# A change to a kernel

A Trainium2 kernel in Tile for eight cores. Each change is traced through the code before it is run; then its result is given, and at the end why.

## The inputs

From the reference program:

~~~python
kernel_name = 'mk_decoder_postln_d1_seqx_r4_f30bfd'
~~~

The reference program's inputs, by name, type and shape, before any split over the cores:

~~~text
x: bfloat16 [4, 512, 256]
ctx_1024: bfloat16 [4, 64, 256]
L0_attn_w_q: bfloat16 [256, 256]
L0_attn_w_k: bfloat16 [256, 256]
L0_attn_w_v: bfloat16 [256, 256]
L0_attn_w_o: bfloat16 [256, 256]
L0_xattn_wq: bfloat16 [256, 256]
L0_xattn_bq: bfloat16 [256]
L0_xattn_wk: bfloat16 [256, 256]
L0_xattn_bk: bfloat16 [256]
L0_xattn_wv: bfloat16 [256, 256]
L0_xattn_bv: bfloat16 [256]
L0_xattn_wo: bfloat16 [256, 256]
L0_xattn_bo: bfloat16 [256]
L0_ffn_router_w: bfloat16 [8, 256]
L0_ffn_w1: bfloat16 [8, 1024, 256]
L0_ffn_w2: bfloat16 [8, 256, 1024]
~~~

## The kernel

This version passes the check below.

~~~python
import concourse.bass as bass
import concourse.tile as tile
from concourse import mybir
from concourse.libnrt import PhysicalAddress, fabric_of
from concourse.masks import make_identity
BF = mybir.dt.bfloat16
F32 = mybir.dt.float32
I32 = mybir.dt.int32
ALU = mybir.AluOpType
ACT = mybir.ActivationFunctionType
AX = mybir.AxisListType
ET = mybir.EngineType
EIGHT = ("core_a", "core_b", "hbm")
FOUR = ("core_a", "core_b")
def input_shard_spec():
    return {
        "x": (FOUR, None, None),
        "ctx_1024": (FOUR, None, None),
        "L0_ffn_w1": (EIGHT, None, None),
        "L0_ffn_w2": (EIGHT, None, None),
    }
def kernel(tc, ins, outs):
    nc = tc.nc
    out = outs[0]
    x, ctx = ins["x"], ins["ctx_1024"]
    half = nc.sync.partition_id() % 2
    V, A, G, PE = nc.vector, nc.scalar, nc.gpsimd, nc.tensor
    with tc.tile_pool(name="w", bufs=1) as W, tc.tile_pool(name="s", bufs=2) as S, tc.tile_pool(name="e", bufs=12) as E, \
            tc.tile_pool(name="h", bufs=6) as H, tc.tile_pool(name="p", bufs=1, space=bass.MemoryType.PSUM) as P:
        def psS():
            return P.tile([128, 1024], F32, name="ps_s", tag="s", bufs=2)
        def psM(dt=F32):
            return P.tile([128, 512 if dt == F32 else 1024], dt, name="ps_m", tag="m", bufs=2)
        def psO(dt=F32):
            return P.tile([128, 512 if dt == F32 else 1024], dt, name="ps_o", tag="o", bufs=1)
        def psA():
            return P.tile([128, 512], F32, name="ps_a", tag="a", bufs=1)
        def psL(dt=F32):
            return P.tile([128, 1024 if dt == F32 else 2048], dt, name="ps_l", tag="s", bufs=2)
        xin = W.tile([128, 4, 256], BF, name="xin")
        xown = W.tile([128, 2, 256], BF, name="xown")
        sw = W.tile([128, 4, 2, 256], BF, name="sw")
        xw = W.tile([128, 4, 2, 256], BF, name="xw")
        w1n = W.tile([128, 8, 256], BF, name="w1n")
        w2n = W.tile([128, 2, 1024], BF, name="w2n")
        ctxn = W.tile([64, 256], BF, name="ctxn")
        rwn = W.tile([8, 256], BF, name="rwn")
        bqk = W.tile([128, 2, 2], BF, name="bqk")
        bv = W.tile([1, 256], BF, name="bv")
        bo = W.tile([1, 256], BF, name="bo")
        def ldw(eng, dst, i, n):
            eng.dma_start(out=dst[:, i], in_=ins[n].rearrange("(c p) d -> p c d", p=128))
        ldw(A, sw, 1, "L0_attn_w_k")
        ldw(A, sw, 0, "L0_attn_w_q")
        for i in range(2):
            nc.sync.dma_start(out=xin[:, 2 * i:2 * i + 2, :], in_=x[0, 256 * i:256 * i + 256, :].rearrange("(c p) d -> p c d", p=128))
        A.preload_act_table_set("natural_log_exp_and_others")
        A.dma_start(out=w1n[:], in_=ins["L0_ffn_w1"][0].rearrange("(c p) d -> p c d", p=128))
        nc.sync.dma_start(out=w2n[:], in_=ins["L0_ffn_w2"][0].rearrange("(c p) d -> p c d", p=128))
        ldw(nc.sync, sw, 2, "L0_attn_w_v")
        ldw(nc.sync, sw, 3, "L0_attn_w_o")
        nc.sync.dma_start(out=xown[:], in_=x[0, bass.ds(half * 256, 256), :].rearrange("(c p) d -> p c d", p=128))
        nc.sync.dma_start(out=ctxn[:], in_=ctx[0])
        for i, n in ((1, "k"), (2, "v"), (0, "q"), (3, "o")):
            nc.sync.dma_start(out=xw[:, i], in_=ins["L0_xattn_w" + n].rearrange("(c p) d -> p c d", p=128))
        for i, n in enumerate(("q", "k")):
            nc.sync.dma_start(out=bqk[:, i], in_=ins["L0_xattn_b" + n].rearrange("(c p) -> p c", p=128))
        nc.sync.dma_start(out=bv[:], in_=ins["L0_xattn_bv"].rearrange("(o d) -> o d", o=1))
        nc.sync.dma_start(out=bo[:], in_=ins["L0_xattn_bo"].rearrange("(o d) -> o d", o=1))
        nc.sync.dma_start(out=rwn[:], in_=ins["L0_ffn_router_w"][:, :])
        kc = W.tile([1, 4], I32, name="kc")
        for i, v in enumerate((1, 128, 2, 8)):
            V.memset(kc[:, i:i + 1], v)
        junk = W.tile([128, 512], BF, name="junk")
        V.memset(junk[:], 0.0)
        def warm(ps, n, lhsT, rhs):
            for _ in range(n):
                PE.matmul(ps, lhsT, rhs, start=True, stop=True)
        ident = W.tile([128, 128], BF, name="ident")
        make_identity(nc, ident[:])
        pi = W.tile([128, 1], I32, name="pi")
        G.iota(pi[:], pattern=[[0, 1]], base=0, channel_multiplier=1)
        cg = W.tile([128, 8], F32, name="cg")
        G.iota(cg[:], pattern=[[1, 8]], base=0, channel_multiplier=0, allow_small_or_imprecise_dtypes=True)
        pg = W.tile([128, 1], I32, name="pg")
        V.tensor_scalar(pg[:], pi[:], 4, None, op0=ALU.logical_shift_right)
        pgf = W.tile([128, 1], F32, name="pgf")
        V.tensor_copy(pgf[:], pg[:])
        rowm = W.tile([128, 8], F32, name="rowm")
        V.tensor_scalar(rowm[:], cg[:], pgf[:], None, op0=ALU.is_equal)
        par1 = W.tile([128, 1], I32, name="par1")
        V.tensor_scalar(par1[:], pg[:], 1, None, op0=ALU.bitwise_and)
        msk = W.tile([128, 2], F32, name="msk")
        V.tensor_copy(msk[:, 1:2], par1[:])
        V.tensor_scalar(msk[:, 0:1], par1[:], -1.0, 1.0, op0=ALU.mult, op1=ALU.add)
        shift = W.tile([128, 1], F32, name="shift")
        G.memset(shift[:], -76.0)
        nhalf = W.tile([128, 1], F32, name="nhalf")
        G.memset(nhalf[:], -0.5)
        epst = W.tile([128, 1], F32, name="epst")
        G.memset(epst[:], 1e-5)
        va = W.tile([128, 4, 16, 17], BF, name="va")
        G.memset(va[:, :, :, 16:17], 1.0)
        ones = W.tile([128, 128], BF, name="ones")
        G.memset(ones[:], 1.0)
        v2b = W.tile([128, 8, 2, 17], BF, name="v2b")
        G.memset(v2b[:], 0.0)
        G.memset(v2b[0:64, :, 0, 16:17], 1.0)
        G.memset(v2b[64:128, :, 1, 16:17], 1.0)
        ebase = W.tile([128, 8], F32, name="ebase")
        G.memset(ebase[:], 2.718281828459045)
        tri = W.tile([128, 128], F32, name="tri")
        G.iota(tri[:], pattern=[[1, 128]], base=0, channel_multiplier=-1, allow_small_or_imprecise_dtypes=True)
        ups = W.tile([128, 128], BF, name="ups")
        G.tensor_scalar(ups[:], tri[:], 0.0, None, op0=ALU.is_gt)
        iof = W.tile([128, 128], F32, name="iof")
        G.iota(iof[:], pattern=[[1, 128]], base=1, channel_multiplier=0, allow_small_or_imprecise_dtypes=True)
        io1 = W.tile([128, 128], BF, name="io1")
        G.tensor_copy(io1[:], iof[:])
        NY, NH = 3, 3
        yS = [W.tile([128, 2, 128], BF, name=f"yS{i}") for i in range(NY)]
        for i in range(NY):
            G.memset(yS[i][:], 0.0)
        xT = W.tile([128, 2, 512], BF, name="xT")
        swT = W.tile([128, 4, 2, 256], BF, name="swT")
        kT = W.tile([128, 2, 2, 512], BF, name="kT")
        qs = W.tile([128, 2, 256], BF, name="qs")
        qz = W.tile([128, 2, 4, 256], BF, name="qz")
        V.memset(qz[:, 0].rearrange("p a b -> p (a b)"), 0.0)
        G.memset(qz[:, 1].rearrange("p a b -> p (a b)"), 0.0)
        rec = W.tile([128, 4, 16], F32, name="rec")
        ctxT = W.tile([128, 2, 64], BF, name="ctxT")
        rwT = W.tile([128, 2, 8], BF, name="rwT")
        k2T = W.tile([128, 2, 64], BF, name="k2T")
        k2b = W.tile([128, 2, 8, 64], BF, name="k2b")
        bqf = W.tile([128, 2, 2], F32, name="bqf")
        x2 = W.tile([128, 2, 256], BF, name="x2")
        Pm = W.tile([128, 2, 8, 128], BF, name="Pm")
        ws = W.tile([128, 2, 8], F32, name="ws")
        GT = W.tile([128, 2, 8, 128], BF, name="GT")
        xg = W.tile([128, 2, 8, 2, 128], BF, name="xg")
        wown = [W.tile([128, 2048], BF, name=f"wown{i}") for i in range(2)]
        wall = [W.tile([128, 8, 2048], BF, name=f"wall{i}") for i in range(2)]
        res = W.tile([128, 2, 256], BF, name="res")
        rall = [W.tile([128, 8, 256], BF, name=f"rall{t}") for t in range(2)]
        def transposes(ps, srcs, w=128):
            for i, s in enumerate(srcs):
                p = s.shape[0]
                PE.transpose(ps[:s.shape[1], i * w:i * w + p], s, ident[:p, :p])
        def swtr(i, copy):
            ps = psM(BF)
            transposes(ps, [sw[:, i, t, c * 128:(c + 1) * 128] for c in range(2) for t in range(2)])
            copy(swT[:, i].rearrange("p c d -> p (c d)"), ps[:, 0:512])
        def xtr(i, copy):
            ps = psL(BF)
            transposes(ps, [xin[:, 2 * i + t, c * 128:(c + 1) * 128] for c in range(2) for t in range(2)])
            copy(xT[:, :, i * 256:i * 256 + 256], ps[:, 0:512].rearrange("p (c q) -> p c q", c=2))
        pqs = {}
        def qproj(c):
            pqs[c] = pq = psO()
            for k in range(2):
                PE.matmul(pq[:, 0:256], swT[:, 0, k, c * 128:(c + 1) * 128], xT[:, k, bass.ds(qoff, 256)], start=k == 0, stop=k == 1)
            if c == 0:
                for j in range(2):
                    r = slice(32 * j, 32 * j + 32)
                    V.tensor_copy(qz[r, c, j, 0:128], pq[r, 0:128])
            V.tensor_copy(qs[:, c, :], pq[:, 0:256])
            for j in (2, 3) if c == 0 else range(4):
                r = slice(32 * j, 32 * j + 32)
                V.tensor_copy(qz[r, c, j, :], qs[r, c, :])
        def kproj(c):
            pk = psM()
            for k in range(2):
                PE.matmul(pk[:], swT[:, 1, k, c * 128:(c + 1) * 128], xT[:, k, :], start=k == 0, stop=k == 1)
            for par in range(2):
                if c:
                    V.tensor_scalar(kT[:, c, par, :], pk[:], msk[:, par:par + 1], None, op0=ALU.mult)
                else:
                    A.activation(kT[:, c, par, :], pk[:], ACT.Copy, scale=msk[:, par:par + 1])
        def qrest():
            for j in range(2):
                r = slice(32 * j, 32 * j + 32)
                V.tensor_copy(qz[r, 0, j, 128:256], qs[r, 0, 128:256])
        es = {}
        pos_ = {}
        def scores(i):
            t, c, par, jj = i >> 3, (i >> 2) & 1, (i >> 1) & 1, i & 1
            ps = psS()
            for kt in range(4):
                PE.matmul(ps[:, kt * 256:kt * 256 + 256].rearrange("p (j q) -> p j q", j=2), kT[:, c, par, kt * 128:(kt + 1) * 128],
                          qz[:, c, 2 * jj:2 * jj + 2, t * 128:(t + 1) * 128], start=True, stop=True)
            e = E.tile([128, 4, 2, 128], BF, name="e")
            A.activation(e[:].rearrange("p a b c -> p (a b c)"), ps[:], ACT.Exp, scale=0.25, bias=shift[:])
            es[i] = e
        def norm(po, a, t, kind, h0, n):
            v = po.rearrange("p (h d) -> p h d", d=17)
            r = rec[:, kind * 2 + t, h0:h0 + n]
            V.reciprocal(r, v[:, :, 16])
            V.tensor_tensor(a.rearrange("p (h d) -> p h d", d=16), v[:, :, 0:16], r.unsqueeze(2).to_broadcast([128, n, 16]), op=ALU.mult)
        at = [S.tile([128, 256], BF, name="at") for _ in range(2)]
        aT = [S.tile([128, 2, 128], BF, name="aT") for _ in range(2)]
        def av(i):
            t, c, par, jj = i >> 3, (i >> 2) & 1, (i >> 1) & 1, i & 1
            if i % 4 == 0:
                pos_[t, c] = psA()
            po = pos_[t, c]
            for j2 in range(2):
                h = 4 * jj + 2 * j2 + par
                for kt in range(4):
                    PE.matmul(po[:, h * 17:h * 17 + 17], es[i][:, kt, j2, :], va[:, kt, c * 8 + h, :], start=kt == 0, stop=kt == 3)
            if i % 4 == 3:
                norm(po[:, 0:136], at[t][:, c * 128:(c + 1) * 128], t, 0, c * 8, 8)
        def avT(t, c):
            pt = psO(BF)
            transposes(pt, [at[t][:, c * 128:(c + 1) * 128]])
            V.tensor_copy(aT[t][:, c, :], pt[:, 0:128])
        def ln(src, dst, on_act):
            st = S.tile([128, 6], F32, name="ln_st")
            V.bn_stats(st[:], src)
            mv = S.tile([128, 2], F32, name="ln_mv")
            V.bn_aggr(mv[:], st[:])
            rs = S.tile([128, 1], F32, name="ln_rs")
            if on_act:
                A.activation(rs[:], mv[:, 1:2], ACT.Ln, bias=epst[:])
                A.activation(rs[:], rs[:], ACT.Exp, scale=-0.5)
            else:
                V.tensor_scalar(rs[:], mv[:, 1:2], 1e-5, None, op0=ALU.add)
                G.tensor_tensor(rs[:], rs[:], nhalf[:], op=ALU.pow)
            V.tensor_scalar(dst, src, mv[:, 0:1], rs[:], op0=ALU.subtract, op1=ALU.mult)
        def chain(t, slow=False):
            pool = psL if t else psM
            late = psO if t else psM
            ps = pool()
            PE.matmul(ps[:, 0:256], ident[:], xown[:, t, :], start=True, stop=False)
            for k in range(2):
                PE.matmul(ps[:, 0:256], aT[t][:, k, :], swT[:, 3, k, :], start=False, stop=k == 1)
            x1 = S.tile([128, 256], BF, name="x1")
            if t and not slow:
                hot(8, aT[t][:, 0, :])
            ln(ps[:, 0:256], x1[:], slow or t == 1)
            yield
            pt = pool(BF)
            transposes(pt, [x1[:, 0:128], x1[:, 128:256]])
            x1T = S.tile([128, 2, 128], BF, name="x1T")
            V.tensor_copy(x1T[:].rearrange("p a b -> p (a b)"), pt[:, 0:256])
            yield
            pq = pool()
            for c in range(2):
                for k in range(2):
                    PE.matmul(pq[:, c * 128:c * 128 + 128], xw[:, 0, k, c * 128:(c + 1) * 128], x1T[:, k, :], start=k == 0, stop=k == 1)
            q2T = S.tile([128, 2, 128], BF, name="q2T")
            e2 = S.tile([128, 8, 128], BF, name="e2")
            e2s[t] = e2
            for c in range(2):
                V.tensor_scalar(q2T[:, c, :], pq[:, c * 128:c * 128 + 128], bqf[:, 0, c:c + 1], None, op0=ALU.add)
            yield
            for c in range(2):
                px = pool()
                if slow:
                    PE.matmul(px[:, 0:512], q2T[:, c, :], k2b[:, c].rearrange("p a b -> p (a b)"), start=True, stop=True)
                    pxv = px[:, 0:512].rearrange("p (h k) -> p h k", h=8)
                    mx = S.tile([128, 8], F32, name="mx")
                    V.tensor_reduce(mx[:], pxv, axis=AX.X, op=ALU.max)
                    d = S.tile([128, 8, 64], F32, name="d", bufs=1)
                    V.tensor_tensor(d[:], pxv, mx[:].unsqueeze(2).to_broadcast([128, 8, 64]), op=ALU.subtract)
                    ex = S.tile([128, 512], BF, name="ex", bufs=1)
                    A.activation(ex[:], d[:].rearrange("p a b -> p (a b)"), ACT.Exp, scale=0.25)
                    px = psO(BF)
                    transposes(px, [ex[:, j * 128:(j + 1) * 128] for j in range(4)])
                    V.tensor_copy(e2[:, c * 4:c * 4 + 4, :].rearrange("p a b -> p (a b)"), px[:, 0:512])
                    continue
                for j in range(4):
                    PE.matmul(px[:, j * 128:j * 128 + 128], k2b[:, c, 2 * j:2 * j + 2, :].rearrange("p a b -> p (a b)"), q2T[:, c, :], start=True, stop=True)
                A.activation(e2[:, c * 4:c * 4 + 4, :].rearrange("p a b -> p (a b)"), px[:, 0:512], ACT.Exp, scale=0.25)
            yield
            po = late()
            for cj in range(8):
                PE.matmul(po[:, cj * 34:cj * 34 + 34], e2[:, cj, :], v2b[:, cj].rearrange("p a b -> p (a b)"), start=True, stop=True)
            a2 = S.tile([128, 256], BF, name="a2")
            norm(po[:, 0:272], a2[:], t, 1, 0, 16)
            yield
            pt = late(BF)
            transposes(pt, [a2[:, 0:128], a2[:, 128:256]])
            a2T = S.tile([128, 2, 128], BF, name="a2T")
            V.tensor_copy(a2T[:].rearrange("p a b -> p (a b)"), pt[:, 0:256])
            yield
            ps = late()
            PE.matmul(ps[:, 0:256], ident[:], x1[:], start=True, stop=False)
            PE.matmul(ps[:, 0:256], ones[0:1, :], bo[:], start=False, stop=False)
            for k in range(2):
                PE.matmul(ps[:, 0:256], a2T[:, k, :], xw[:, 3, k, :], start=False, stop=k == 1)
            ln(ps[:, 0:256], x2[:, t, :], slow)
            yield
            pt = late(BF)
            transposes(pt, [x2[:, t, 0:128], x2[:, t, 128:256]])
            x2T = S.tile([128, 2, 128], BF, name="x2T")
            V.tensor_copy(x2T[:].rearrange("p a b -> p (a b)"), pt[:, 0:256])
            yield
            pr = late()
            for k in range(2):
                PE.matmul(pr[:, 0:8], x2T[:, k, :], rwT[:, k, :], start=k == 0, stop=k == 1)
            lg = S.tile([128, 8], F32, name="lg")
            V.tensor_copy(lg[:], pr[:, 0:8])
            m8 = S.tile([128, 8], F32, name="m8")
            V.max(m8[:], lg[:])
            cnt = S.tile([128, 8], BF, name="cnt")
            V.tensor_scalar(cnt[:], lg[:], m8[:, 1:2], None, op0=ALU.is_ge)
            yield
            pc = late()
            PE.matmul(pc[:, 0:8], ups[:], cnt[:], start=True, stop=True)
            PE.matmul(pc[:, 8:16], ones[:], cnt[:], start=True, stop=True)
            V.tensor_scalar(nreg[t][:], pc[0:1, 8:16], 1.0, None, op0=ALU.max)
            pos = S.tile([128, 8], F32, name="pos")
            V.scalar_tensor_tensor(pos[:], pc[:, 0:8], 1.0, cnt[:], op0=ALU.add, op1=ALU.mult)
            shapes(t)
            yield
            for e in range(8):
                V.tensor_scalar(Pm[:, t, e, :], io1[:], pos[:, e:e + 1], None, op0=ALU.is_equal)
                pd = psM()
                for k in range(2):
                    PE.matmul(pd[:, k * 128:k * 128 + 128].shape_from_register(SR[t, ET.PE][e]), x2[:, t, k * 128:(k + 1) * 128],
                              Pm[:, t, e, :].shape_from_register(SR[t, ET.PE][e]), start=k == 0, stop=True, skip_group_check=True)
                V.tensor_copy(xg[:, t, e, :, :].shape_from_register(SR[t, ET.DVE][e]), pd[:, 0:256].rearrange("p (k s) -> p k s", k=2).shape_from_register(SR[t, ET.DVE][e]))
                yield
            pe = S.tile([128, 8], F32, name="pe")
            zs = S.tile([128, 1], F32, name="zs")
            V.tensor_scalar(pe[:], lg[:], m8[:, 0:1], None, op0=ALU.subtract)
            if slow:
                A.activation(pe[:], pe[:], ACT.Exp)
            else:
                G.tensor_tensor(pe[:], ebase[:], pe[:], op=ALU.pow)
            V.tensor_reduce(zs[:], pe[:], axis=AX.X, op=ALU.add)
            V.reciprocal(zs[:], zs[:])
            wr = S.tile([128, 8], BF, name="wr")
            V.tensor_scalar(wr[:], pe[:], zs[:], None, op0=ALU.mult)
            pw = psO() if t else psM()
            for e in range(8):
                PE.matmul(pw[:, e:e + 1], Pm[:, t, e, :], wr[:, e:e + 1], start=True, stop=True)
            V.tensor_copy(ws[:, t, :], pw[:, 0:8])
            yield
            pt = psO(BF) if t else psM(BF)
            transposes(pt, [Pm[:, t, e, :] for e in range(8)])
            V.tensor_copy(GT[:, t].rearrange("p a b -> p (a b)"), pt[:, 0:1024])
            yield
        SR, e2s = {}, {}
        zb = W.tile([128, 1], F32, name="zb")
        zj = W.tile([128, 1], F32, name="zj")
        def shapes(t):
            why = "a tile has 128 tokens"
            for et, eng, d in ((ET.DVE, V, 2), (ET.PE, PE, 0), (ET.Activation, A, 3)):
                one, big, dim = KC[et][0], KC[et][0 if et == ET.PE else 1], KC[et][d]
                _, ns = nc.values_load_multi_w_load_instructions(nreg[t][0:1, :], engines=[et], min_val=0, max_val=128, skip_runtime_bounds_check_because=why)
                SR[t, et] = [eng.shape_register(8 * t + e) for e in range(8)]
                for g in range(2):
                    eng.move_shape(SR[t, et][g * 4:g * 4 + 4], [[(one, ns[g * 4 + i]), (big, dim), (one, one), (one, one)] for i in range(4)])
        KC = {}
        def consts():
            for et in (ET.PE, ET.Activation, ET.DVE):
                KC[et] = nc.values_load_multi_w_load_instructions(kc[0:1, :], engines=[et], min_val=1, max_val=256, skip_runtime_bounds_check_because="constants")[1]
        nreg = [W.tile([1, 8], I32, name=f"nreg{t}") for t in range(2)]
        def flipw(j, src):
            ps = psO(BF)
            transposes(ps, src)
            V.tensor_copy(wown[j // 2][:, j % 2 * 1024:(j % 2 + 1) * 1024], ps[:])
        def xprep():
            ps = psM(BF)
            for c in range(2):
                PE.transpose(ps[:, c * 64:c * 64 + 64], ctxn[:, c * 128:(c + 1) * 128], ident[0:64, 0:64])
                PE.transpose(ps[:, 128 + c * 8:136 + c * 8], rwn[:, c * 128:(c + 1) * 128], ident[0:8, 0:8])
            V.tensor_copy(ctxT[:].rearrange("p a b -> p (a b)"), ps[:, 0:128])
            V.tensor_copy(rwT[:].rearrange("p a b -> p (a b)"), ps[:, 128:144])
            G.tensor_copy(bqf[:], bqk[:])
            yield
            ps = psM()
            for c in range(2):
                for k in range(2):
                    PE.matmul(ps[:, c * 64:c * 64 + 64], xw[:, 1, k, c * 128:(c + 1) * 128], ctxT[:, k, :], start=k == 0, stop=k == 1)
                V.tensor_scalar(k2T[:, c, :], ps[:, c * 64:c * 64 + 64], bqf[:, 1, c:c + 1], None, op0=ALU.add)
                G.tensor_tensor(k2b[:, c], k2T[:, c, :].unsqueeze(1).to_broadcast([128, 8, 64]), rowm[:].unsqueeze(2).to_broadcast([128, 8, 64]), op=ALU.mult)
            yield
            ps = psM()
            for r in range(2):
                o = ps[r * 64:r * 64 + 64, 0:256]
                for k in range(2):
                    PE.matmul(o, ctxT[:, k, :], xw[:, 2, k, :], start=k == 0, stop=False)
                PE.matmul(o, ones[0:1, 0:64], bv[:], start=False, stop=True)
                pv = o.rearrange("p (s r d) -> p s r d", s=8, r=2)
                V.tensor_copy(v2b[r * 64:r * 64 + 64, :, r, 0:16], pv[:, :, r, :])
            yield
        def vprep():
            swtr(2, V.tensor_copy)
            yield
            for g in range(2):
                ps = psM()
                for i in range(2):
                    kt = 2 * g + i
                    for k in range(2):
                        PE.matmul(ps[:, i * 256:i * 256 + 256], xT[:, k, kt * 128:(kt + 1) * 128], swT[:, 2, k, :], start=k == 0, stop=k == 1)
                V.tensor_copy(va[:, 2 * g:2 * g + 2, :, 0:16], ps[:].rearrange("p (t h d) -> p t h d", t=2, d=16))
                yield
        def bcast(i):
            with tc.collective(replica_groups=[list(range(8))], shared_outs=[wall[i][:]], sems=1, stream=f"w{i}") as cc:
                (recv,) = cc.sems
                inc = cc.remote_dma_broadcast_einops(wall[i][:], wown[i][:], remote_sem=recv, repeat="R p f -> S p R f")
                cc.wait_inc(recv, inc, acquire=[wall[i][:]])
        step = lambda g, n=1: [next(g, None) for _ in range(n)]
        w1s = [[w1n[:, t, j * 128:(j + 1) * 128] for t in range(8)] for j in range(2)]
        w2s = [[w2n[:, c, h * 128:(h + 1) * 128] for h in range(j * 4, j * 4 + 4) for c in range(2)] for j in range(2)]
        vp, xp, ch = vprep(), xprep(), [chain(0), chain(1)]
        hot = lambda n, lhsT: warm(psS()[:, 0:256], n, lhsT, junk[:, 0:256])
        w1T = wall[0][:].rearrange("p e (k h) -> p e k h", k=2)
        w2T = wall[1][:].rearrange("p e (h d) -> p e h d", h=8)
        hTs = [W.tile([128, 8, 128], BF, name=f"hT{i}") for i in range(NH)]
        pys, yvs = {}, {}
        accs = []
        bad = W.tile([1, 1], I32, name="bad")
        def check_sums():
            ok = S.tile([128, 64], F32, name="ok")
            rv = rec[:].rearrange("p a b -> p (a b)")
            V.tensor_scalar(ok[:], rv, 1e-36, None, op0=ALU.is_ge)
            V.scalar_tensor_tensor(ok[:], rv, 1e33, ok[:], op0=ALU.is_le, op1=ALU.mult)
            om = S.tile([128, 1], BF, name="om")
            V.tensor_reduce(om[:], ok[:], axis=AX.X, op=ALU.min)
            pf = psM()
            PE.matmul(pf[0:1, 0:1], om[:], ones[:, 0:1], start=True, stop=True)
            V.tensor_scalar(bad[:], pf[0:1, 0:1], 127.5, None, op0=ALU.is_lt)
        def zero():
            V.scalar_tensor_tensor(zb[:], e2s[1][:, 7, 0:1], 0.0, e2s[0][:, 7, 0:1], op0=ALU.mult, op1=ALU.mult)
            A.activation(zj[:], zb[:], ACT.Gelu)
        def up(u):
            t, e = u >> 3, u & 7
            rp, ra = SR[t, ET.PE][e], SR[t, ET.Activation][e]
            ph = psS()
            phv = ph[:].rearrange("p (i s) -> p i s", i=8)
            for hc in range(8):
                for k in range(2):
                    PE.matmul(phv[:, hc].shape_from_register(rp), w1T[:, e, k, hc * 128:hc * 128 + 128], xg[:, t, e, k].shape_from_register(rp), start=k == 0, stop=k == 1)
            A.activation(hTs[u % NH][:].shape_from_register(ra), phv.shape_from_register(ra), ACT.Gelu, bias=zb[:])
        def down(u):
            t, e = u >> 3, u & 7
            rp, rv = SR[t, ET.PE][e], SR[t, ET.DVE][e]
            py = psM()
            pyv = py[:, 0:256].rearrange("p (c s) -> p c s", c=2)
            for hc in range(8):
                for c in range(2):
                    PE.matmul(pyv[:, c].shape_from_register(rp), w2T[:, e, hc, c * 128:c * 128 + 128], hTs[u % NH][:, hc].shape_from_register(rp),
                              start=(hc == 0 and c == 0), stop=hc == 7, skip_group_check=True)
            V.tensor_copy(yS[u % NY][:].shape_from_register(rv), pyv.shape_from_register(rv))
        def flip(u):
            t, e = u >> 3, u & 7
            pt = psM(BF)
            transposes(pt, [yS[u % NY][:, c, :] for c in range(2)])
            yv = S.tile([128, 256], BF, name="yv", bufs=3)
            V.tensor_scalar(yv[:], pt[:, 0:256], ws[:, t, e:e + 1], None, op0=ALU.mult)
            yvs[u] = yv
        def resid(t):
            PE.matmul(accs[t][:, 0:256], ident[:], x2[:, t, :], start=True, stop=False)
        def comb(u):
            t, e = u >> 3, u & 7
            PE.matmul(accs[t][:, 0:256], GT[:, t, e, :], yvs[u][:], start=False, stop=e == 7)
        ch0 = lambda n=1: step(ch[0], n)
        ch1 = lambda n=1: step(ch[1], n)
        with tc.manual_schedule(engines={ET.PE}):
            qoff = (nc.tensor.partition_id() % 2) * 256
            consts()
            warm(psS()[:, 0:512], 3, junk[:, 0:128], junk[:])
            swtr(1, V.tensor_copy)
            xtr(0, A.copy)
            xtr(1, V.tensor_copy)
            swtr(0, V.tensor_copy)
            qproj(0)
            kproj(0)
            scores(0)
            scores(1)
            kproj(1)
            qproj(1)
        qrest()
        for i in range(16):
            if i + 2 < 16:
                scores(i + 2)
            if i < 2:
                step(vp, 1 + i)
            if i in (1, 2, 4, 5):
                f = i - 1 if i < 3 else i - 2
                flipw(f, (w1s + w2s)[f])
                if f % 2:
                    bcast(f // 2)
            if i == 7:
                swtr(3, V.tensor_copy)
            if i in (8, 9, 10):
                step(xp)
            for k in {3: (0, 1), 14: (12, 13), 15: (14, 15)}.get(i, (i - 2,) if i >= 4 else ()):
                av(k)
                if k % 4 == 3:
                    avT(k >> 3, (k >> 2) & 1)
            if i in (9, 11, 12, 13, 14):
                ch0()
        ch1()
        ch0()
        ch1()
        ch0()
        ch1()
        ch1()
        zero()
        ch0()
        ch1()
        ch0()
        ch1()
        ch0()
        ch1()
        ch0(8)
        check_sums()
        up(0)
        up(1)
        ch1(3)
        ch0(2)
        accs.append(psA())
        resid(0)
        for u in range(0, 18):
            ch1({5: 1, 6: 2, 7: 2, 8: 3, 9: 1, 10: 1}.get(u, 0))
            if u + 2 < 16:
                up(u + 2)
            if u == 10:
                accs.append(psO())
                resid(1)
            if 0 <= u < 16:
                down(u)
            if 0 <= u - 1 < 16:
                flip(u - 1)
            if 0 <= u - 2 < 16:
                comb(u - 2)
            if u == 9:
                ln(accs[0][:, 0:256], res[:, 0, :], False)
        ln(accs[1][:, 0:256], res[:, 1, :], False)
        def slow_attention(t):
            for c in range(2):
                po = psA()
                for h in range(8):
                    ps = psS()
                    PE.matmul(ps[:, 0:512], qz[:, c, h >> 1, t * 128:(t + 1) * 128], kT[:, c, h & 1, :], start=True, stop=True)
                    nm = S.tile([128, 1], F32, name="nm")
                    V.tensor_reduce(nm[:], ps[:, 0:512], axis=AX.X, op=ALU.max)
                    V.tensor_scalar(nm[:], nm[:], -0.25, None, op0=ALU.mult)
                    ex = S.tile([128, 512], BF, name="ex", bufs=1)
                    A.activation(ex[:], ps[:, 0:512], ACT.Exp, scale=0.25, bias=nm[:])
                    pt = psM(BF)
                    transposes(pt, [ex[:, kt * 128:(kt + 1) * 128] for kt in range(4)])
                    eT = S.tile([128, 512], BF, name="eT", bufs=1)
                    V.tensor_copy(eT[:], pt[:, 0:512])
                    for kt in range(4):
                        PE.matmul(po[:, h * 17:h * 17 + 17], eT[:, kt * 128:(kt + 1) * 128], va[:, kt, c * 8 + h, :], start=kt == 0, stop=kt == 3)
                norm(po[:, 0:136], at[t][:, c * 128:(c + 1) * 128], t, 0, c * 8, 8)
                avT(t, c)
        def slow_path():
            for t in range(2):
                slow_attention(t)
                step(chain(t, True), 20)
                accs[t] = psA()
                resid(t)
                for u in range(8 * t, 8 * t + 8):
                    up(u)
                    down(u)
                    flip(u)
                    comb(u)
                ln(accs[t][:, 0:256], res[:, t, :], True)
        DISP = (ET.PE, ET.Activation, ET.DVE)
        regs = {et: nc.values_load_multi_w_load_instructions(bad[0:1, 0:1], engines=[et], min_val=0, max_val=1, skip_runtime_bounds_check_because="a flag")[1][0] for et in DISP}
        for arm in tc.Switch(regs, 2):
            if arm == 1:
                slow_path()
        of = out.rearrange("b s d -> (b s) d").rearrange("(r t p) d -> p r t d", r=8, t=2)
        fabric = fabric_of("TRN2")
        def route(src, dst):
            return fabric.reachable_engines(src.rid, src.se_id, dst.rid, dst.se_id)
        with tc.collective(replica_groups=[list(range(8))], shared_outs=[r[:] for r in rall], sems=2, stream="out") as cc:
            for arm in tc.SwitchCoreId([ET.Pool, ET.SP], n=128):
                chip = [PhysicalAddress.from_rid_pnc(arm.pa.rid, p) for p in range(8)]
                root = next(p for p in chip if p.to_logical() % 8 == 0)
                rank = arm.logical % 8
                if rank:
                    for t in range(2):
                        cc.remote_dma(rall[t][:, rank, :], res[:, t, :], remote_sem=cc.sems[t], dma_engine_mask=route(arm.pa, root), pid=root.pnc, routing_id=root.rid)
                else:
                    cc.wait_entry_barrier(synchronizes=[r[:] for r in rall])
                    nc.sync.dma_start(out=of[:, 0, :, :], in_=res[:])
                    got = sum(route(p, root).bit_count() for p in chip if p.to_logical() % 8)
                    for t in range(2):
                        cc.wait_inc(cc.sems[t], got, acquire=[rall[t][:]])
                        nc.sync.dma_start(out=of[:, 1:8, t, :], in_=rall[t][:, 1:8, :])
~~~

## The check

Each version is built for the chip and then run in the instruction-level simulator with its race detector on. The run must end, and the outputs must be finite and agree with the reference within bounds. A version can fail by a data race, a semaphore race, a deadlock, NaN or inf, wrong values, a read of memory that it has not written, or a refusal by the build. The simulator fills memory that was never written with NaN and refuses most reads of bytes that still belong to an earlier tile. Tile gives a tile its slot at its first write; tiles of one tag take their slots in the order in which the code first writes them, while other ready work may be reordered; a deadlock over slots is found when the kernel is built.

## Change 1, to the kernel above

~~~diff
--- before.py
+++ after.py
@@ -25,6 +25,7 @@
     x, ctx = ins["x"], ins["ctx_1024"]
     half = nc.sync.partition_id() % 2
     V, A, G, PE = nc.vector, nc.scalar, nc.gpsimd, nc.tensor
+    ALONE = 4
     with tc.tile_pool(name="w", bufs=1) as W, tc.tile_pool(name="s", bufs=2) as S, tc.tile_pool(name="e", bufs=12) as E, \
             tc.tile_pool(name="h", bufs=6) as H, tc.tile_pool(name="p", bufs=1, space=bass.MemoryType.PSUM) as P:
         def psS():
@@ -68,8 +69,8 @@
         nc.sync.dma_start(out=bv[:], in_=ins["L0_xattn_bv"].rearrange("(o d) -> o d", o=1))
         nc.sync.dma_start(out=bo[:], in_=ins["L0_xattn_bo"].rearrange("(o d) -> o d", o=1))
         nc.sync.dma_start(out=rwn[:], in_=ins["L0_ffn_router_w"][:, :])
-        kc = W.tile([1, 4], I32, name="kc")
-        for i, v in enumerate((1, 128, 2, 8)):
+        kc = W.tile([1, 6], I32, name="kc")
+        for i, v in enumerate((1, 128, 2, 8, 4, 256)):
             V.memset(kc[:, i:i + 1], v)
         junk = W.tile([128, 512], BF, name="junk")
         V.memset(junk[:], 0.0)
@@ -117,10 +118,10 @@
         G.iota(iof[:], pattern=[[1, 128]], base=1, channel_multiplier=0, allow_small_or_imprecise_dtypes=True)
         io1 = W.tile([128, 128], BF, name="io1")
         G.tensor_copy(io1[:], iof[:])
-        NY, NH = 3, 3
-        yS = [W.tile([128, 2, 128], BF, name=f"yS{i}") for i in range(NY)]
+        NY = 3
+        ySs = [W.tile([128, 4, 128], BF, name=f"yS{i}") for i in range(NY)]
         for i in range(NY):
-            G.memset(yS[i][:], 0.0)
+            G.memset(ySs[i][:], 0.0)
         xT = W.tile([128, 2, 512], BF, name="xT")
         swT = W.tile([128, 4, 2, 256], BF, name="swT")
         kT = W.tile([128, 2, 2, 512], BF, name="kT")
@@ -138,7 +139,7 @@
         Pm = W.tile([128, 2, 8, 128], BF, name="Pm")
         ws = W.tile([128, 2, 8], F32, name="ws")
         GT = W.tile([128, 2, 8, 128], BF, name="GT")
-        xg = W.tile([128, 2, 8, 2, 128], BF, name="xg")
+        xg = W.tile([128, 8, 4, 128], BF, name="xg")
         wown = [W.tile([128, 2048], BF, name=f"wown{i}") for i in range(2)]
         wall = [W.tile([128, 8, 2048], BF, name=f"wall{i}") for i in range(2)]
         res = W.tile([128, 2, 256], BF, name="res")
@@ -309,18 +310,36 @@
             pc = late()
             PE.matmul(pc[:, 0:8], ups[:], cnt[:], start=True, stop=True)
             PE.matmul(pc[:, 8:16], ones[:], cnt[:], start=True, stop=True)
-            V.tensor_scalar(nreg[t][:], pc[0:1, 8:16], 1.0, None, op0=ALU.max)
+            if t:
+                V.tensor_tensor(nreg[1][:], pc[0:1, 8:16], c0[:], op=ALU.max)
+            else:
+                V.tensor_scalar(nreg[0][:], pc[0:1, 8:8 + ALONE], 1.0, None, op0=ALU.max)
+                V.tensor_scalar(c0[:, ALONE:], pc[0:1, 8 + ALONE:16], 1.0, None, op0=ALU.max)
             pos = S.tile([128, 8], F32, name="pos")
             V.scalar_tensor_tensor(pos[:], pc[:, 0:8], 1.0, cnt[:], op0=ALU.add, op1=ALU.mult)
+            place = lambda e: V.tensor_scalar(Pm[:, t, e, :], io1[:], pos[:, e:e + 1], None, op0=ALU.is_equal)
+            order = [*range(ALONE, 8), *range(ALONE)] if t else range(8)
+            for e in order[:2]:
+                place(e)
             shapes(t)
             yield
-            for e in range(8):
-                V.tensor_scalar(Pm[:, t, e, :], io1[:], pos[:, e:e + 1], None, op0=ALU.is_equal)
+            for i, e in enumerate(order):
+                if i > 1:
+                    place(e)
                 pd = psM()
                 for k in range(2):
-                    PE.matmul(pd[:, k * 128:k * 128 + 128].shape_from_register(SR[t, ET.PE][e]), x2[:, t, k * 128:(k + 1) * 128],
-                              Pm[:, t, e, :].shape_from_register(SR[t, ET.PE][e]), start=k == 0, stop=True, skip_group_check=True)
-                V.tensor_copy(xg[:, t, e, :, :].shape_from_register(SR[t, ET.DVE][e]), pd[:, 0:256].rearrange("p (k s) -> p k s", k=2).shape_from_register(SR[t, ET.DVE][e]))
+                    w = 128 if e < ALONE else 256
+                    PE.matmul(pd[:, k * w:k * w + 128], x2[:, t, k * 128:(k + 1) * 128], Pm[:, t, e, :], start=k == 0, stop=True, skip_group_check=True)
+                src = pd[:, 0:2 * w].rearrange("p (k s) -> p k s", k=2)[:, :, 0:128]
+                if e < ALONE:
+                    dst = xg[:, e, 2 * t:2 * t + 2, :]
+                    if t:
+                        dst, src = dst.shape_from_register(DR[e]), src.shape_from_register(DR[e])
+                else:
+                    dst = xg[:, e].rearrange("p (k t) s -> p k t s", k=2)[:, :, t]
+                    if t:
+                        dst, src = dst.shape_from_register(DR[e]), src.shape_from_register(DR[e])
+                (V.tensor_copy if t else A.copy)(dst, src)
                 yield
             pe = S.tile([128, 8], F32, name="pe")
             zs = S.tile([128, 1], F32, name="zs")
@@ -340,24 +359,36 @@
             yield
             pt = psO(BF) if t else psM(BF)
             transposes(pt, [Pm[:, t, e, :] for e in range(8)])
-            V.tensor_copy(GT[:, t].rearrange("p a b -> p (a b)"), pt[:, 0:1024])
-            yield
-        SR, e2s = {}, {}
+            (V.tensor_copy if t else A.copy)(GT[:, t].rearrange("p a b -> p (a b)"), pt[:, 0:1024])
+            yield
+        SR, DR, e2s = {}, {}, {}
         zb = W.tile([128, 1], F32, name="zb")
         zj = W.tile([128, 1], F32, name="zj")
         def shapes(t):
             why = "a tile has 128 tokens"
-            for et, eng, d in ((ET.DVE, V, 2), (ET.PE, PE, 0), (ET.Activation, A, 3)):
-                one, big, dim = KC[et][0], KC[et][0 if et == ET.PE else 1], KC[et][d]
-                _, ns = nc.values_load_multi_w_load_instructions(nreg[t][0:1, :], engines=[et], min_val=0, max_val=128, skip_runtime_bounds_check_because=why)
-                SR[t, et] = [eng.shape_register(8 * t + e) for e in range(8)]
-                for g in range(2):
-                    eng.move_shape(SR[t, et][g * 4:g * 4 + 4], [[(one, ns[g * 4 + i]), (big, dim), (one, one), (one, one)] for i in range(4)])
+            for et, eng in ((ET.DVE, V), (ET.PE, PE), (ET.Activation, A)):
+                one, big, two, eight, four, wide = KC[et]
+                _, ns = nc.values_load_multi_w_load_instructions(nreg[t][:], engines=[et], min_val=0, max_val=128, skip_runtime_bounds_check_because=why)
+                def regs(first, es, dim):
+                    r = [eng.shape_register(first + i) for i in range(len(es))]
+                    for g in range(0, len(es), 4):
+                        eng.move_shape(r[g:g + 4], [[(one, ns[e]), dim, (one, one), (one, one)] for e in es[g:g + 4]])
+                    return dict(zip(es, r))
+                alone = {ET.DVE: (big, two), ET.PE: (one, one), ET.Activation: (big, eight)}[et]
+                both = {ET.DVE: (big, four), ET.PE: (big, two), ET.Activation: (big, eight)}[et]
+                SR[et, t] = regs(4 * t, range(ALONE), alone)
+                if t:
+                    if et == ET.DVE:
+                        DR.update(SR[et, t])
+                        DR.update(regs(12, range(ALONE, 8), (wide, two)))
+                    SR[et, 2] = regs(8, range(ALONE, 8), both)
         KC = {}
         def consts():
             for et in (ET.PE, ET.Activation, ET.DVE):
                 KC[et] = nc.values_load_multi_w_load_instructions(kc[0:1, :], engines=[et], min_val=1, max_val=256, skip_runtime_bounds_check_because="constants")[1]
-        nreg = [W.tile([1, 8], I32, name=f"nreg{t}") for t in range(2)]
+        c0 = W.tile([1, 8], F32, name="c0")
+        G.memset(c0[:], 1.0)
+        nreg = [W.tile([1, n], I32, name=f"nreg{n}") for n in (ALONE, 8)]
         def flipw(j, src):
             ps = psO(BF)
             transposes(ps, src)
@@ -410,9 +441,7 @@
         hot = lambda n, lhsT: warm(psS()[:, 0:256], n, lhsT, junk[:, 0:256])
         w1T = wall[0][:].rearrange("p e (k h) -> p e k h", k=2)
         w2T = wall[1][:].rearrange("p e (h d) -> p e h d", h=8)
-        hTs = [W.tile([128, 8, 128], BF, name=f"hT{i}") for i in range(NH)]
-        pys, yvs = {}, {}
-        accs = []
+        hts, yvs, acc = {}, {}, []
         bad = W.tile([1, 1], I32, name="bad")
         def check_sums():
             ok = S.tile([128, 64], F32, name="ok")
@@ -421,43 +450,67 @@
             V.scalar_tensor_tensor(ok[:], rv, 1e33, ok[:], op0=ALU.is_le, op1=ALU.mult)
             om = S.tile([128, 1], BF, name="om")
             V.tensor_reduce(om[:], ok[:], axis=AX.X, op=ALU.min)
-            pf = psM()
+            pf = psO()
             PE.matmul(pf[0:1, 0:1], om[:], ones[:, 0:1], start=True, stop=True)
             V.tensor_scalar(bad[:], pf[0:1, 0:1], 127.5, None, op0=ALU.is_lt)
         def zero():
             V.scalar_tensor_tensor(zb[:], e2s[1][:, 7, 0:1], 0.0, e2s[0][:, 7, 0:1], op0=ALU.mult, op1=ALU.mult)
             A.activation(zj[:], zb[:], ACT.Gelu)
         def up(u):
-            t, e = u >> 3, u & 7
-            rp, ra = SR[t, ET.PE][e], SR[t, ET.Activation][e]
-            ph = psS()
-            phv = ph[:].rearrange("p (i s) -> p i s", i=8)
-            for hc in range(8):
-                for k in range(2):
-                    PE.matmul(phv[:, hc].shape_from_register(rp), w1T[:, e, k, hc * 128:hc * 128 + 128], xg[:, t, e, k].shape_from_register(rp), start=k == 0, stop=k == 1)
-            A.activation(hTs[u % NH][:].shape_from_register(ra), phv.shape_from_register(ra), ACT.Gelu, bias=zb[:])
+            t, e = u
+            rp, ra = SR[ET.PE, t][e], SR[ET.Activation, t][e]
+            for hq in range(2 if t == 2 else 1):
+                ph = psS()
+                if t == 2:
+                    phv = ph[:].rearrange("p (i t s) -> p i t s", i=4, t=2)
+                    rhs = [xg[:, e, 2 * k:2 * k + 2, :] for k in range(2)]
+                else:
+                    phv = ph[:].rearrange("p (i s) -> p i s", i=8)
+                    rhs = [xg[:, e, 2 * t + k, :] for k in range(2)]
+                for i in range(phv.shape[1]):
+                    hc = hq * 4 + i
+                    for k in range(2):
+                        PE.matmul(phv[:, i].shape_from_register(rp), w1T[:, e, k, hc * 128:hc * 128 + 128], rhs[k].shape_from_register(rp), start=k == 0, stop=k == 1)
+                hT = H.tile([128, 8, 128], BF, name="hT")
+                A.activation(hT[:].shape_from_register(ra), ph[:].rearrange("p (a s) -> p a s", s=128).shape_from_register(ra), ACT.Gelu, bias=zb[:])
+                hts[u, hq] = hT
+                yield
         def down(u):
-            t, e = u >> 3, u & 7
-            rp, rv = SR[t, ET.PE][e], SR[t, ET.DVE][e]
-            py = psM()
-            pyv = py[:, 0:256].rearrange("p (c s) -> p c s", c=2)
-            for hc in range(8):
-                for c in range(2):
-                    PE.matmul(pyv[:, c].shape_from_register(rp), w2T[:, e, hc, c * 128:c * 128 + 128], hTs[u % NH][:, hc].shape_from_register(rp),
-                              start=(hc == 0 and c == 0), stop=hc == 7, skip_group_check=True)
-            V.tensor_copy(yS[u % NY][:].shape_from_register(rv), pyv.shape_from_register(rv))
+            t, e = u
+            rp, rv = SR[ET.PE, t][e], SR[ET.DVE, t][e]
+            n = 4 if t == 2 else 2
+            py = psM()[:, 0:n * 128].rearrange("p (a s) -> p a s", s=128)
+            pyv = py.rearrange("p (c t) s -> p c t s", c=2) if t == 2 else py
+            for hq in range(n // 2):
+                for i in range(16 // n):
+                    hc = hq * 4 + i
+                    hT = hts[u, hq][:, 2 * i:2 * i + 2, :] if t == 2 else hts[u, hq][:, i, :]
+                    for c in range(2):
+                        PE.matmul(pyv[:, c].shape_from_register(rp), w2T[:, e, hc, c * 128:c * 128 + 128], hT.shape_from_register(rp),
+                                  start=(hc == 0 and c == 0), stop=hc == 7, skip_group_check=True)
+                if hq == n // 2 - 1:
+                    yS = ySs[seq.index(u) % NY][:, 0:n, :]
+                    V.tensor_copy(yS.shape_from_register(rv), py.shape_from_register(rv))
+                yield
         def flip(u):
-            t, e = u >> 3, u & 7
-            pt = psM(BF)
-            transposes(pt, [yS[u % NY][:, c, :] for c in range(2)])
-            yv = S.tile([128, 256], BF, name="yv", bufs=3)
-            V.tensor_scalar(yv[:], pt[:, 0:256], ws[:, t, e:e + 1], None, op0=ALU.mult)
+            t, e = u
+            pt = (psO if t else psM)(BF)
+            yS = ySs[seq.index(u) % NY]
+            ts = range(2) if t == 2 else (t,)
+            transposes(pt, [yS[:, c * len(ts) + i, :] for i in range(len(ts)) for c in range(2)])
+            yv = S.tile([128, 2, 256], BF, name="yv", bufs=4)
+            for i, tt in enumerate(ts):
+                V.tensor_scalar(yv[:, i, :], pt[:, i * 256:i * 256 + 256], ws[:, tt, e:e + 1], None, op0=ALU.mult)
             yvs[u] = yv
         def resid(t):
-            PE.matmul(accs[t][:, 0:256], ident[:], x2[:, t, :], start=True, stop=False)
+            if t == 0:
+                acc.append(psA())
+            PE.matmul(acc[-1][:, t * 256:t * 256 + 256], ident[:], x2[:, t, :], start=t == 0, stop=False, skip_group_check=True)
         def comb(u):
-            t, e = u >> 3, u & 7
-            PE.matmul(accs[t][:, 0:256], GT[:, t, e, :], yvs[u][:], start=False, stop=e == 7)
+            t, e = u
+            for i, tt in enumerate(range(2) if t == 2 else (t,)):
+                PE.matmul(acc[-1][:, tt * 256:tt * 256 + 256], GT[:, tt, e, :], yvs[u][:, i, :], start=False, stop=u == seq[-1], skip_group_check=True)
+        seq = [(0, e) for e in range(ALONE)] + [(2, e) for e in range(ALONE, 8)] + [(1, e) for e in range(ALONE)]
         ch0 = lambda n=1: step(ch[0], n)
         ch1 = lambda n=1: step(ch[1], n)
         with tc.manual_schedule(engines={ET.PE}):
@@ -504,34 +557,35 @@
         zero()
         ch0()
         ch1()
-        ch0()
+        ch0(2)
         ch1()
-        ch0()
+        ch0(2)
         ch1()
-        ch0(8)
-        check_sums()
-        up(0)
-        up(1)
+        ch0(6)
+        upg = [up(u) for u in seq]
+        step(upg[0])
+        step(upg[1])
+        ch0(2)
         ch1(3)
-        ch0(2)
-        accs.append(psA())
         resid(0)
-        for u in range(0, 18):
-            ch1({5: 1, 6: 2, 7: 2, 8: 3, 9: 1, 10: 1}.get(u, 0))
-            if u + 2 < 16:
-                up(u + 2)
-            if u == 10:
-                accs.append(psO())
+        for i in range(14):
+            ch1({2: 2, 3: 2, 4: 2, 5: 2, 6: 2}.get(i, 0))
+            if i == 6:
                 resid(1)
-            if 0 <= u < 16:
-                down(u)
-            if 0 <= u - 1 < 16:
-                flip(u - 1)
-            if 0 <= u - 2 < 16:
-                comb(u - 2)
-            if u == 9:
-                ln(accs[0][:, 0:256], res[:, 0, :], False)
-        ln(accs[1][:, 0:256], res[:, 1, :], False)
+            un = upg[i + 2] if i + 2 < 12 else iter(())
+            dn = down(seq[i]) if i < 12 else iter(())
+            step(dn)
+            step(un)
+            if 0 <= i - 1 < 12:
+                flip(seq[i - 1])
+            step(dn)
+            if 0 <= i - 2 < 12:
+                comb(seq[i - 2])
+            step(un)
+            if i == 7:
+                check_sums()
+        for t in range(2):
+            ln(acc[-1][:, t * 256:t * 256 + 256], res[:, t, :], False)
         def slow_attention(t):
             for c in range(2):
                 po = psA()
@@ -555,14 +609,15 @@
             for t in range(2):
                 slow_attention(t)
                 step(chain(t, True), 20)
-                accs[t] = psA()
-                resid(t)
-                for u in range(8 * t, 8 * t + 8):
-                    up(u)
-                    down(u)
-                    flip(u)
-                    comb(u)
-                ln(accs[t][:, 0:256], res[:, t, :], True)
+            resid(0)
+            resid(1)
+            for u in seq:
+                step(up(u), 3)
+                step(down(u), 3)
+                flip(u)
+                comb(u)
+            for t in range(2):
+                ln(acc[-1][:, t * 256:t * 256 + 256], res[:, t, :], True)
         DISP = (ET.PE, ET.Activation, ET.DVE)
         regs = {et: nc.values_load_multi_w_load_instructions(bad[0:1, 0:1], engines=[et], min_val=0, max_val=1, skip_runtime_bounds_check_because="a flag")[1][0] for et in DISP}
         for arm in tc.Switch(regs, 2):
~~~

### Trace

1. The diff, hunk by hunk.
 - `ALONE = 4`; `kc` grows to six constants (1, 128, 2, 8, 4, 256).
 - `ySs`: three tiles [128, 4, 128], zeroed; `hTs` gives way to pool tiles `hT` in `H` (6 slots).
 - `xg` becomes [128, 8, 4, 128].
 - In `chain`: `nreg`/`c0` counts, `place`, `order`, full-width dispatch matmuls with pitch `w`, copies on ACT for t=0.
 - `shapes`: registers 0-3, 4-7, 8-11, and on DVE 12-15.
 - `check_sums` moves to tag "o".
 - `up` and `down` become generators; units are (0, e), (2, e), (1, e); `flip` uses tag "o" or "m"; there is one accumulator bank in tag "a".
 - The driver loop has 14 trips with new `ch1` counts; the slow path is regrouped.

2. Constants and registers. `one, big, two, eight, four, wide = KC[et]` unpacks six values from a `kc[0:1, :]` of width 6, each within 1..256. Shape registers: `regs(4 * t, ...)` gives 0-3 and 4-7, `regs(8, ...)` 8-11, `regs(12, ...)` 12-15. No index repeats and the highest is 15, the same as the old 8*1+7.

3. Counts. Is `c0` complete when chain 1 reads it? `G.memset(c0[:], 1.0)` writes all eight, and chain 0 step 10 overwrites columns 4-7. Chain 1 step 10 then takes `V.tensor_tensor(nreg[1][:], pc[0:1, 8:16], c0[:], op=ALU.max)`, with one PSUM input and one SBUF input, which VectorE allows. Experts 0-3 get max(count1, 1); experts 4-7 get the larger of both tiles' counts.

4. Dispatch layout. For e=5, w=256: k=0 writes `pd` columns 0-127 and k=1 writes 256-383. Only k=0 has start. The Trainium skill's PSUM page says that such a matmul clears the bits of its whole bank, so k=1 overwrites. The copy lands at xg index 2k+t; its DVE register has step 256, matching source and destination. For e=1, t=1, the step is 128 on both sides. Chain 0 copies all 128 columns and chain 1 copies n. `up` reads n columns for both tiles with n the maximum, so all are written.

5. `up` and `down` shapes. A joint unit uses four blocks of 256 fp32 columns per `ph`, two per bank, so none crosses a bank. `hT` index 2i+t agrees with `hts[u, hq][:, 2 * i:2 * i + 2, :]`. `py` is 512 columns, one bank; start at hc=0, c=0 clears it, and c=1 then overwrites. Unwritten columns of a fresh `hT` are not read, since the same n drives `ra` and `rp`.

6. Accumulator. `resid(0)` clears the bank. `resid(1)` at i=6 finds columns 256-511 with bits clear and overwrites. The first `comb` touching tile 1 is `comb(seq[4])`, also at i=6 but after it. This order holds on the PE.

7. Slots. At i=4, `down(seq[4])` opens one "m" slot, and `flip(seq[3])`, t=0, takes the other. For later units `flip` uses "o". Tag "a" holds only the accumulator until both `ln` calls. No cycle shows.

8. Chain steps. `chain` has yields 1-10 through `shapes`, 11-18 for the experts, 19 after `V.tensor_copy(ws[:, t, :], pw[:, 0:8])`, and 20 after `GT`. Before the driver, ch0 runs 5+2+1+2+2+6+2 = 20 steps, so `ws[:, 0]` and `GT[:, 0]` are complete. ch1 runs 4+3+3 = 10 steps. In the loop, `{2: 2, 3: 2, 4: 2, 5: 2, 6: 2}` gives steps 11-12 at i=2, 13-14 at i=3, 15-16 at i=4, 17-18 at i=5 and 19-20 at i=6.

9. Is `xg` in time? The order is 4,5,6,7,0,1,2,3. At i=2 `up(seq[4])` = (2, 4) follows step 11. At i=5 `up(seq[7])` = (2, 7) follows step 14 of i=3. At i=6 `up(seq[8])` = (1, 0) follows step 15 of i=4. All are in time.

10. Is `ws` in time? `flip(seq[i - 1])` at i=5 takes seq[4] = (2, 4), so `ts = range(2)`, and its second trip executes
 `V.tensor_scalar(yv[:, i, :], pt[:, i * 256:i * 256 + 256], ws[:, tt, e:e + 1], None, op0=ALU.mult)`
 with tt=1, e=4. By then ch1 has reached step 18. The write of `ws[:, 1, :]` is step 19, emitted at i=6.
 Could another line fill it? `ws` is a plain `W.tile([128, 2, 8], F32, name="ws")` with no memset; its only writer is the chain, and chain 0 wrote only `ws[:, 0, :]`. The slow path comes after the loop. The read therefore precedes the first write in code order. Tile tracks dependencies in traced order, so it orders the later write behind this read instead of before it.

11. Cross-check against the old numbering. There ch1 reached 11, 13, 15, 18, 19 at u=5..9, and `flip(8)`, the first to use tile 1's weights, came at u=9, just after step 19. The new loop puts the first such flip at i=5 while step 19 stays at i=6, one trip late. `GT[:, 1]` is met in time: `comb(seq[4])` at i=6 follows step 20. By `flip(seq[5])` at i=6, `ws` is written too, so only expert 4's tile-1 weight is read early.

12. Consequence. The [128, 1] scalar operand holds bytes that nobody wrote, which the simulator fills with NaN. The product would carry into `yvs[(2, 4)]`, `comb`, and the second half of the accumulator, hence `res[:, 1, :]`.

13. Weighing. Registers, layouts, banks and slots close. The early read of `ws[:, 1, 4:5]` happens on every schedule, because the traced order fixes it. The forecast is failure by a read of memory never written; NaN in the output would be its later symptom.

Verdict before the run: it reads memory that it has not written, or goes out of bounds (chance of passing: 4 in 100).

### Result

The version read memory that it had not written, or went out of bounds.

~~~text
concourse.bass_interp.WorkerFailure: Worker process crashed during simulation: 1 (exit code 1), 2 (exit code 1), 3 (exit code 1), 4 (exit code 1), 5 (exit code 1), 6 (exit code 1), 7 (exit code 1), 8 (exit code 1)
Worker 1 raised RuntimeError: Attempt to read data for sbuf tensor ws_216 (id: 54) accessed memory that's uninitialized
(The other workers' errors are in this exception's `raised`, and on stderr.)
~~~

## Trying a fix

Steps 8 and 10 found it: the uninitialized `ws_216` of the message is the tile `ws`, read as `ws[:, 1, 4:5]` by `flip(seq[4])` at i=5, ahead of chain 1's step 19. A repair has to trace that step by i=5; the `ch1` counts decide it.

~~~diff
--- before.py
+++ after.py
@@ -570,5 +570,5 @@
         resid(0)
         for i in range(14):
-            ch1({2: 2, 3: 2, 4: 2, 5: 2, 6: 2}.get(i, 0))
+            ch1({2: 2, 3: 2, 4: 2, 5: 3, 6: 1}.get(i, 0))
             if i == 6:
                 resid(1)
~~~

Trip 5 now traces steps 17 to 19 before `flip(seq[4])`, so all of `ws[:, 1, :]` precedes its first reader. Step 20 stays at i=6, before `comb(seq[4])`, and the total stays 10. The new order puts `pw` ahead of that flip's `pt` in the single "o" slot; `pw` is released by the copy into `ws`, so no cycle follows. What remains is a hidden fault in the joint layouts, the shared accumulator bank or the untested slow path. Chance of passing: 85 in 100.

The patched version passed the check.

The run confirms the cause: with the copy into `ws[:, 1, :]` traced in trip 5, ahead of `flip(seq[4])`, the version passes; it was not run on a chip. The patch cures the fault. It drops no part of the change. Trip 5 now carries three chain steps and trip 6 one. Besides the true dependency, one slot order turns round: in the single "o" slot the `pt` of `flip(seq[4])` now comes after `pw`, so its transposes also wait for the copy into `ws`. The `ch1` counts are not the only place for a repair: tracing step 19 in a still earlier trip, or `flip(seq[4])` after step 19 of trip 6 and the `comb` that reads it later still, would also put the write before the read. The second was not run.

## Why change 1 failed

The deciding rule comes from the code: the read is traced before its only producer, and Tile derives dependencies from traced order, so no wait can supply the value. Before the change the single-tile units protected it: the first to need tile 1's weights, `flip(8)`, came at u=9, after that trip's chain step. On a chip (not run) tile 1 would be scaled for expert 4 by whatever the bytes held, so harm follows from the code.

The trace in hindsight. The forecast of the trace was right, and by the real cause. Steps 8 and 10 decided it, and their counts hold when recounted; so does step 11's comparison with the old schedule. The patched version keeps the register, layout, bank and slot changes of steps 2 to 7 and passes, so on the path that the check runs they hold together in the simulator, though no run tested one of them alone. No step rested on left-out lines.

To carry over. When a change regroups units so that one unit consumes two tiles' data, recount the generator steps that produce every per-tile operand, the late scale weights as well as the inputs, against the trip in which the first joint unit reads them.
